# A change to a kernel

A Trainium2 kernel in raw Bass. Each change is traced through the code before it is run; then its result is given, and at the end why.

## The inputs

From the reference program:

~~~python
kernel_name = 'mk_gnn_ffn_d1_gnn_r32_6d5f16'
~~~

The reference program's inputs, by name, type and shape:

~~~text
x: float32 [3125, 256]
src: int32 [53125]
dst: int32 [53125]
L0_gnn_W1: float32 [256, 256]
L0_gnn_a1_src: float32 [4, 64]
L0_gnn_a1_dst: float32 [4, 64]
L0_gnn_b1: float32 [256]
L0_gnn_ln_g: float32 [256]
L0_gnn_ln_b: float32 [256]
L0_gnn_W2: float32 [256, 256]
L0_gnn_a2_src: float32 [1, 256]
L0_gnn_a2_dst: float32 [1, 256]
L0_gnn_b2: float32 [256]
L0_ffn_Wr: float32 [256, 8]
L0_ffn_br: float32 [8]
L0_ffn_ln_g: float32 [8, 256]
L0_ffn_ln_b: float32 [8, 256]
L0_ffn_W1: float32 [8, 256, 1024]
L0_ffn_b1: float32 [8, 1024]
L0_ffn_W2: float32 [8, 1024, 256]
L0_ffn_b2: float32 [8, 256]
~~~

## The kernel

This version passes the check below. Parts that the changes do not touch are left out, as marked.

~~~python
import numpy as np
import concourse.bass as bass
from concourse import mybir
from contextlib import ExitStack
P = 128
N, D = 3125, 256
HEADS, CH = 4, 64
E_IN = 53125
LOOPS = 625
EXPERTS, HID = 8, 1024
SLOPE, EPS = 0.2, 1e-5
NT = (N + P - 1) // P
LAST = N - (NT - 1) * P
NPAD = NT * P
ROWS = (E_IN + P - 1) // P
LOOP_ROWS = (LOOPS + P - 1) // P
EMPTY_ROW = ROWS + LOOP_ROWS
PAD_ROWS = EMPTY_ROW + 1
PAD_DST = 9999
WIN = 16
PER_TILE = P // WIN
NW = (N + WIN - 1) // WIN
NO_DST = NW * WIN
VISITS = 3
RUN = 32
KEYS = NT * WIN
SPAN = 3
WCOLS = NT * PER_TILE
W1T = HEADS * (CH + 1)
T1W = W1T + HEADS
W2T = D + 1
T2W = W2T + 1
GENW = W1T
SPREAD = 60.0
ND = 12
DW = ND * PER_TILE
B1 = ((0, 1),) + tuple((t, min(3, ND - t)) for t in range(1, ND, 3))
B2 = tuple((t, min(2, ND - t)) for t in range(0, ND, 2))
Q1, Q2 = len(B1) * NT, len(B2) * NT
PAIR = 5
PW = 2 * WIN
PAIRS = (NW - DW) // 2
EDGE_TILES = range(ND, NT)
GROUP_N, GROUP_V = (DW, PAIRS), (VISITS, PAIR)
GROUP_R = tuple(n * P // RUN for n in GROUP_V)
PER_STEP = 3
SLOTS1 = 3
SLOTS2 = 8
ROW_SLOTS = (3, 4)
W_AT, W_PAIR = SLOTS1 * HEADS * 384, PAIR * P
W2_AT = 3328
MAX_TILES = (2 * N + EXPERTS * (P - 1)) // P + EXPERTS - 1
SLOT_TILES = 96
CHOICE_ROWS = 2 * NPAD
SET = 5
FC = HID // P
XCHUNKS = (0, 6, 12, 18, NT)
BIG = 3.0e38
GCOLS = 424
GBATCH = GCOLS // 4
assert max(GROUP_N) <= P and DW * VISITS <= 512 and PAIR * P <= (PAD_ROWS - ROWS) * P
assert LOOP_ROWS <= ND and (NW - DW) % 2 == 0
assert MAX_TILES + NT + 1 <= SLOT_TILES
def windows_of(t):
    return [t * PER_TILE + i for i in range(PER_TILE) if t * PER_TILE + i < NW]
def visits_of(b):
    t0, k = B1[b]
    return [(w, v) for t in range(t0, t0 + k) for w in windows_of(t) for v in range(VISITS)]
FIRST_VISITS = visits_of(0)
N_FIRST = len(FIRST_VISITS)
VISITS_AT = {}
_u = N_FIRST
for _b in range(1, len(B1)):
    for _n, (_w, _v) in enumerate(visits_of(_b)):
        VISITS_AT.setdefault((_b - 1) * NT + _n // PER_STEP, []).append((_w, _v, _u))
        _u += 1
def last_pair(t):
    return min((t - ND + 1) * PER_TILE // 2, PAIRS) - 1
PAIR1 = [Q1 - 95 + p * 86 // PAIRS for p in range(PAIRS)]
PAIR2 = [3 + p * (Q2 - 15) // PAIRS for p in range(PAIRS)]
def at_step(steps):
    table = {}
    for n, q in enumerate(steps):
        table.setdefault(q, []).append(n)
    return table
PAIR1_AT, PAIR2_AT = at_step(PAIR1), at_step(PAIR2)
USES = [("window", w) for w in windows_of(0)]
for _q in range(Q1):
    USES += [("window", w) for w, v, u in VISITS_AT.get(_q, ()) if v == 0]
    USES += [("pair", p) for p in PAIR1_AT.get(_q, ())]
USE_OF = {_use: _n for _n, _use in enumerate(USES)}
class Group:
    def __init__(self, tiles, dense, end):
        self.tiles, self.dense, self.end = list(tiles), dense, end
def plan1():
    groups = [Group(range(t0, t0 + k), True, NT * (b + 1)) for b, (t0, k) in enumerate(B1)]
    for t in range(ND, NT, 2):
        tl = range(t, min(t + 2, NT))
        groups.append(Group(tl, False, PAIR1[last_pair(tl[-1])] + 8 * (2 - len(tl))))
    for g in groups:
        n = len(g.tiles)
        g.spread = [g.end + 1 + 2 * i for i in range(n)] if g.dense else []
        g.copy = [q + 2 for q in g.spread]
        g.norm = [q + 3 for q in g.spread] if g.dense else [g.end + 3 + i for i in range(n)]
        g.root = g.norm[-1] + 1
        g.refine = g.root + 1
    groups.sort(key=lambda g: g.refine)
    taken = [q for g in groups for q in g.spread]
    last = 0
    for g in groups:
        g.turn = []
        for i in range(len(g.tiles)):
            q = max(last + 2, g.refine + 1)
            while any(a - 2 < q < a + 3 for a in taken):
                q += 1
            g.turn.append(q)
            last = q
    return groups
def plan2():
    groups = [Group(range(t0, t0 + k), True, NT * (j + 1)) for j, (t0, k) in enumerate(B2)]
    groups += [Group([t], False, PAIR2[last_pair(t)] + 2) for t in EDGE_TILES]
    groups.sort(key=lambda g: g.end)
    last = turn = 0
    for g in groups:
        g.copy = []
        for i in range(len(g.tiles)):
            last = max(last + 1, g.end + 1 + 2 * i)
            g.copy.append(last)
        g.norm = [q + 1 for q in g.copy]
        g.root = g.norm[-1] + 1
        g.refine = g.root + 1
        g.turn = []
        for i in range(len(g.tiles)):
            turn = max(turn + 2, g.refine + 3)
            g.turn.append(turn)
    return groups
G1, G2 = plan1(), plan2()
ORDER1 = [t for g in G1 for t in g.tiles]
ORDER2 = [t for g in G2 for t in g.tiles]
E1 = {t: e for e, t in enumerate(ORDER1)}
E2 = {t: e for e, t in enumerate(ORDER2)}
ROOT1 = {id(g): n for n, g in enumerate(sorted(G1, key=lambda g: g.root))}
ROOTS2 = {(id(g), k): 4 + len(G1) + n + 1 for n, (_, g, k) in
          enumerate(sorted(((g.root + 2 * k, g, k) for g in G2 for k in range(2)), key=lambda a: (a[0], a[2], G2.index(a[1]))))}
END1 = max(g.turn[-1] for g in G1) + 8
END2 = max(g.turn[-1] for g in G2) + 8
def tiles_at(groups, what, q, late=0):
    return [(g, i, t) for g in groups for i, t in enumerate(g.tiles) if i < len(what(g)) and what(g)[i] + late == q]
SPREADS_BEFORE, TURNS_BEFORE = {}, {}
_a = _b = 0
for _q in range(END1):
    for _g, _i, _t in tiles_at(G1, lambda g: g.spread, _q):
        SPREADS_BEFORE["spread", _t], TURNS_BEFORE["spread", _t] = _a, _b
        _a += 1
    for _g, _i, _t in tiles_at(G1, lambda g: g.turn, _q):
        SPREADS_BEFORE["turn", _t], TURNS_BEFORE["turn", _t] = _a, _b
        _b += 1
ROWS_AT = {1 + 2 * _k: f"edge{_k}" for _k in range((len(EDGE_TILES) + 3) // 4)}
for _j in range(1, len(B2)):
    ROWS_AT[(_j - 1) * NT + 9] = _j
ROWS_OF, LOGITS_BEFORE, ROWS_BEFORE = {}, {}, {}
_a, _b = B1[0][1] + 1, 0
for _q in range(END2):
    if _q in ROWS_AT:
        ROWS_OF[_q], LOGITS_BEFORE["rows", _q] = _a, _b
        _a += 1
    for _g, _i, _t in tiles_at(G2, lambda g: g.turn, _q, 3):
        ROWS_BEFORE[_t] = _a
        _b += 1
VB2 = [B1[0][1]] + [ROWS_OF[(j - 1) * NT + 9] for j in range(1, len(B2))]
def build(nc, x, src, dst, g_w1, g_a1s, g_a1d, g_b1, g_lng, g_lnb, g_w2, g_a2s, g_a2d, g_b2,
          f_wr, f_br, f_lng, f_lnb, f_w1, f_b1, f_w2, f_b2, out):
    f32, i32, bf16, f16, u16 = (mybir.dt.float32, mybir.dt.int32, mybir.dt.bfloat16, mybir.dt.float16, mybir.dt.uint16)
    ALU, ACT, AX = mybir.AluOpType, mybir.ActivationFunctionType, mybir.AxisListType
    RED = bass.bass_isa.ReduceOp
    ds = bass.ds
    def dram(name, shape, dt=f32):
        return nc.dram_tensor(name, shape, dt, kind="Internal").ap()
    escr = dram("edge_runs", (PAD_ROWS * P, 1), i32)
    v_rows = dram("v_rows", (NT, HEADS, P))
    v_pairs = dram("v_pairs", (len(EDGE_TILES), P // PW, HEADS, PW))
    c_all = dram("counts_all", (2, NT, P, NT, P), u16)
    rows1 = dram("rows_1", (NPAD, T1W))
    rows2 = dram("rows_2", (NPAD, T2W))
    gen = dram("general_sums", (NPAD, GENW))
    xtab = dram("xtab", (NPAD, D))
    ytab = dram("ytab", (CHOICE_ROWS + P, D))
    with ExitStack() as ctx:
        def sb(name, shape, dt=f32):
            return ctx.enter_context(nc.sbuf_tensor(name, shape, dt))
        def sem(name):
            return ctx.enter_context(nc.semaphore(name))
        def sems(name, n):
            return [sem(f"{name}{k}") for k in range(n)]
        slots = sb("slots", [P, NT, T1W])
        h2t = sb("h2t", [P, NT, T2W])
        arena = sb("arena", [P, 12800])
        ring_a = sb("ring_a", [P, W_AT + 2 * W_PAIR])
        spare = sb("spare", [P, 2048])
        vbb = sb("vbb", [P, max(4224, 2560 + PAIR * T1W)])
        ohs = sb("ohs", [P, 4, VISITS, P], bf16)
        ohk = sb("ohk", [P, 8, KEYS], bf16)
        lo_s = sb("lo_s", [P, DW, VISITS], bf16)
        kk_s = sb("kk_s", [P, VISITS, DW])
        XB = sb("XB", [P, 2, 2, W1T])
        XE = sb("XE", [P, 2, 2, W1T])
        orow = sb("orow", [P, 5, D])
        xr = orow[:, 2:4, :]
        xn = sb("xn", [P, 4, D])
        xnT = sb("xnT", [P, 4, 2, P])
        st6 = sb("st6", [P, NT, 6])
        mv = sb("mv", [P, NT, 2])
        rstd = sb("rstd", [P, NT])
        vpe = sb("vpe", [P, NT])
        root = sb("root", [P, NT])
        rs1 = sb("rs1", [P, NT])
        rt2 = sb("rt2", [P, NT])
        tmp_c = sb("tmp_c", [P, NT])
        tmp_b = sb("tmp_b", [P, NT])
        rden = sb("rden", [P, 2, HEADS])
        es1 = sb("es1", [P, NT, HEADS])
        ed1 = sb("ed1", [P, NT, HEADS])
        es2 = h2t[:, :, W2T:W2T + 1]
        ed2 = sb("ed2", [P, NT, 1])
        p1 = sb("p1", [P, NT, HEADS])
        u1 = slots[:, :, W1T:T1W]
        v1 = sb("v1", [P, NT, HEADS])
        p2 = sb("p2", [P, NT, 1])
        pu2 = sb("pu2", [P, NT, 1])
        np2 = sb("np2", [P, NT, 1])
        v2 = sb("v2", [P, NT, 1])
        mm8 = sb("mm8", [P, 2 * HEADS])
        mx8 = sb("mx8", [2 * HEADS, 1])
        M8 = sb("M8", [P, 2 * HEADS])
        nm2 = sb("nm2", [P, 2])
        idx_e = sb("idx_e", [P, PAIRS * PAIR], i32)
        dst_e = sb("dst_e", [P, PAIRS * PAIR])
        hit = sb("hit", [P, PAIR * HEADS * PW])
        pe2 = sb("pe2", [P, 2, 2, PAIR])
        glx = sb("glx", [P, 16], i32)
        w1a = sb("w1a", [P, 2, D + 2 * HEADS])
        w2a = sb("w2a", [P, 2, D + 2])
        wr = sb("wr", [P, 2, EXPERTS])
        b1r = sb("b1r", [P, D])
        b2r = sb("b2r", [P, D])
        brr = sb("brr", [P, EXPERTS])
        vecs = sb("vecs", [P, P])
        cols = sb("cols", [P, 100])
        ident = sb("ident", [P, P])
        ones = sb("ones", [P, P])
        upper = sb("upper", [P, P])
        iota_i = ring_a[:, 0:KEYS].bitcast(i32)
        iota_w = sb("iota_w", [P, WCOLS])
        iota_p = iota_w[:, 0:P]
        iota_b = sb("iota_b", [P, P], bf16)
        iota_k = sb("iota_k", [P, KEYS], f16)
        wbase = sb("wbase", [P, WCOLS])
        part_i = sb("part_i", [P, 1], i32)
        part_f = sb("part_f", [P, 1])
        wb_p = sb("wb_p", [P, 2])
        edges = ring_a[:, 4 * 1024:4 * 1024 + 4 * ROWS]
        d_i, s_i, pk = (edges[:, k * ROWS:(k + 1) * ROWS].bitcast(i32) for k in range(3))
        d_f = edges[:, 3 * ROWS:4 * ROWS]
        pk_pad = sb("pk_pad", [P, 6], i32)
        dn_i = sb("dn_i", [P, 2], i32)
        ends_f = sb("ends_f", [P, 2])
        ends_i = sb("ends_i", [P, 2], i32)
        wfl = sb("wfl", [P, 2])
        wfk = sb("wfk", [P, SPAN])
        thk = sb("thk", [P, SPAN])
        cntk = sb("cntk", [P, SPAN])
        stw = sb("stw", [P, 4])
        r0_i = sb("r0_i", [P, 2], i32)
        r0_f = sb("r0_f", [P, 2])
        rows_i = sb("rows_i", [P, 2, max(GROUP_R)], i32)
        bad = sb("bad", [P, 4])
        fl_f = sb("fl_f", [P, 4])
        flags = sb("flags", [P, 2], i32)
        lg = sb("lg", [P, NT, EXPERTS])
        top = sb("top", [P, 2, NT])
        first = sb("first", [P, NT])
        gate = sb("gate", [P, 2, NT])
        valid = sb("valid", [P, NT])
        iota_m8 = sb("iota_m8", [P, EXPERTS])
        pos = sb("pos", [P, 2, NT])
        pos_i = sb("pos_i", [P, 2, NT], i32)
        pa = sb("pa", [P, 2, NT])
        pb = sb("pb", [P, 2, NT])
        pai = sb("pai", [P, 2, NT], i32)
        pbi = sb("pbi", [P, 2, NT], i32)
        cid = sb("cid", [P, 2, NT])
        cid_i = sb("cid_i", [P, 2, NT], i32)
        nt_i = sb("nt_i", [P, EXPERTS], i32)
        ntf = sb("ntf", [P, EXPERTS])
        ecum = sb("ecum", [P, EXPERTS])
        ebase = sb("ebase", [P, EXPERTS])
        etab = sb("etab", [P, 2, EXPERTS], i32)
        slot_g = sb("slot_g", [P, SLOT_TILES], i32)
        slot_s = vecs[:, 0:SLOT_TILES].bitcast(i32)
        gi = sb("gi", [P, 1], i32)
        si = sb("si", [P, 1], i32)
        arena_u = arena[:, :].bitcast(u16)
        C1 = [arena_u[:, (b % 2) * 9600:(b % 2) * 9600 + NT * k * P].rearrange("p (h n) -> p h n", h=NT) for b, (_, k) in enumerate(B1)]
        C2 = [arena_u[:, a:a + 6400].rearrange("p (t h n) -> p t h n", t=2, h=NT) for a in (9600, 0)]
        GL1 = [a.rearrange("p (k c) -> p k c", k=PAIR) for a in
               (arena[:, 9600:9600 + PAIR * T1W], arena[:, 11000:11000 + PAIR * T1W], vbb[:, 2560:2560 + PAIR * T1W])]
        GL2 = [arena[:, a:a + PAIR * T2W].rearrange("p (k c) -> p k c", k=PAIR) for a in (9600, 11000, 8000, 3200)]
        fw1 = [vbb[:, 2176:4224].rearrange("p (k n) -> p k n", k=2), arena[:, 5248:7296].rearrange("p (k n) -> p k n", k=2)]
        fw2 = [spare[:, :].rearrange("p (f n) -> p f n", f=FC),
               arena[:, 7296:9344].rearrange("p (f n) -> p f n", f=FC)]
        slots_f = slots[:, :, :].rearrange("p t c -> p (t c)")
        h2f = h2t[:, :, :].rearrange("p t c -> p (t c)")
        F, F2 = h2f[:, 600:600 + WCOLS], h2f[:, 800:800 + WCOLS]
        EC0, EC1 = GROUP_V[0] * P, GROUP_V[1] * P
        Gk = [h2f[:, 1000:1000 + EC0].bitcast(i32), h2f[:, 1000 + EC0:1000 + EC0 + EC1].bitcast(i32)]
        EDGE = 1000 + EC0 + EC1
        u_lo, u_hi, u_d = (h2f[:, EDGE + k * EC0:EDGE + (k + 1) * EC0].bitcast(i32) for k in range(3))
        f_lo, f_dl, f_v, f_kk = (h2f[:, EDGE + (3 + k) * EC0:EDGE + (4 + k) * EC0] for k in range(4))
        u_src, u_dst = (h2f[:, EDGE + k * EC1:EDGE + (k + 1) * EC1].bitcast(i32) for k in range(2))
        f_src, f_pdl, f_pv = (h2f[:, EDGE + (2 + k) * EC1:EDGE + (3 + k) * EC1] for k in range(3))
        junk = [arena[:, 8000 + k * ROWS:8000 + (k + 1) * ROWS] for k in range(SPAN + 1)]
        g_dl, g_ok = (arena[:, 8000 + k * GCOLS:8000 + (k + 1) * GCOLS] for k in range(2))
        S1 = [ring_a[:, k * HEADS * 384:(k + 1) * HEADS * 384] for k in range(SLOTS1)]
        S2 = [ring_a[:, k * 256:(k + 1) * 256] for k in range(SLOTS2)]
        W1 = [ring_a[:, W_AT + k * W_PAIR:W_AT + (k + 1) * W_PAIR].rearrange("p (e c) -> p e c", c=P) for k in range(2)]
        W2 = [ring_a[:, W2_AT + k * W_PAIR:W2_AT + (k + 1) * W_PAIR].rearrange("p (e c) -> p e c", c=P) for k in range(P // PW)]
        vb1 = vbb[:, 0:1536].rearrange("p (t h n) -> p t h n", h=HEADS, n=P)
        ve1 = [vbb[:, 1536 + k * 512:1536 + (k + 1) * 512] for k in range(2)]
        vb2 = [vbb[:, k * 256:(k + 1) * 256] for k in range(2)]
        ve2 = vbb[:, 512:512 + len(EDGE_TILES) * P]
        vT = F2[0:NT * HEADS, 0:P]
        Wg = ring_a[:, 0:NT * P].rearrange("p (s n) -> p s n", s=NT)
        OT = spare[:, 0:HEADS * 384].rearrange("p (h n) -> p h n", h=HEADS)
        Ct = spare[:, 0:1600].bitcast(u16).rearrange("p (s n) -> p s n", s=NT)
        gd_f, glo_f, ghi_f, gkk_f = (spare[:, k * GCOLS:(k + 1) * GCOLS] for k in range(4))
        a12 = spare[:, 0:4 * D].rearrange("p (l s c) -> p l s c", l=2, s=2)
        prod = spare[:, 4 * D:8 * D].rearrange("p (k s c) -> p k s c", k=2, s=2)
        ohb = h2f[:, 0:2 * NT * P].rearrange("p (k t n) -> p k t n", k=2, t=NT)
        oha = arena[:, 0:2 * NT * SLOT_TILES].rearrange("p (k t n) -> p k t n", k=2, t=NT)
        hid = ring_a[:, 0:HID].rearrange("p (f n) -> p f n", n=P)
        xg = ring_a[:, HID:HID + D]
        xeT = ring_a[:, HID + D:HID + 2 * D].rearrange("p (k n) -> p k n", k=2)
        ys = ring_a[:, HID + 2 * D:HID + 3 * D]
        yl = [arena[:, i * SET * 2 * D:(i + 1) * SET * 2 * D].rearrange("p (t c) -> p t c", t=SET) for i in range(NT // SET)]
        gb_u = orow[:, 0, 0:KEYS // 2].bitcast(u16).rearrange("p (h d) -> p h d", d=WIN)
        dst_g = [d_i, slots_f[:, 0:ROWS].bitcast(i32)]
        src_g = [s_i, slots_f[:, ROWS:2 * ROWS].bitcast(i32)]
        pk_g = [pk, slots_f[:, 2 * ROWS:3 * ROWS].bitcast(i32)]
        dl_g = [(g_dl, g_ok), (slots_f[:, 3 * ROWS:3 * ROWS + GCOLS], slots_f[:, 5 * ROWS:5 * ROWS + GCOLS])]
        lg2, ohm, cand, inc, pos_e = (ring_a[:, W2_AT + k * 200:W2_AT + (k + 1) * 200].rearrange("p (t e) -> p t e", e=EXPERTS) for k in range(5))
        slot_f, slot_e = (ring_a[:, W2_AT + 1400 + k * SLOT_TILES:W2_AT + 1400 + (k + 1) * SLOT_TILES] for k in range(2))
        oh = ring_a[:, W2_AT + 1000:W2_AT + 1400].rearrange("p (k t e) -> p k t e", k=2, e=EXPERTS)
        fb2 = vbb[:, 0:2 * D].rearrange("p (c n) -> p c n", c=2)
        edB = orow[:, 1, 0:P]
        diag = orow[:, 1, P:2 * P]
        gz = xr[:, 0, 0:NT]
        gl = xr[:, 0, 32:32 + NT]
        gm = xr[:, 0, 64:64 + NT]
        ge = xr[:, 0, 96:96 + NT]
        gmx = xr[:, 0, 128:129]
        gmy = xr[:, 0, 129:130]
        bank = [ctx.enter_context(nc.psum_tensor(f"bank{k}", [P, 512], f32)) for k in range(8)]
        HB = (0, 1, 4, 5)
        KEY_BANKS = ((0, 1), (6, 7))
        s_x = sems("x_loaded", 5)
        s_dst = sem("dst_loaded")
        s_srcl = sem("src_loaded")
        s_dn = sem("dst_next_loaded")
        s_w = sem("graph_weights_loaded")
        s_vec = sem("vectors_loaded")
        s_pool = sem("pool_constants")
        s_zero = sem("tail_zeroed")
        s_dve = sem("dve_chain")
        s_F = sem("window_counts_ready")
        s_st = sem("window_starts_summed")
        s_rows = sem("run_indices_ready")
        s_pk = sem("edges_packed")
        s_scr = sem("edges_written")
        s_rg = sems("edge_runs_gathered", 2)
        s_un = sem("edge_keys_ready")
        s_ut = sem("edge_keys_transposed")
        s_lk = sem("edge_keys_in_sbuf")
        s_gz = sem("general_sums_zeroed")
        s_vecT = sem("vectors_transposed")
        s_xn = sem("xn_ready")
        s_T = sem("tile_transposed")
        s_TS = sem("transposed_tile_in_sbuf")
        s_H = sem("tile_projected")
        s_HS = sem("projection_in_sbuf")
        s_HE = sem("scores_in_sbuf")
        s_var = sem("variances_ready")
        s_root = sem("roots_ready")
        s_m8 = sem("local_extremes")
        s_mT = sem("extremes_transposed")
        s_mx = sem("extremes_reduced")
        s_mb = sem("extremes_spread")
        s_em = sem("exponents_ready")
        s_ex = sem("weights_ready")
        s_fl = sem("flags_ready")
        s_vt = sem("v_table_ready")
        s_oh = sem("edge_onehots_ready")
        s_vis = sem("visits_summed")
        s_cw = sem("window_in_sbuf")
        s_dg = sem("extra_loops_added")
        s_cst = sems("counts_stored", 2)
        s_cld = sems("counts_loaded", 2)
        s_vT = sem("v_transposed")
        s_vTs = sem("v_transposed_in_sbuf")
        s_vd = sem("v_rows_written")
        s_vl = sem("v_rows_loaded")
        s_scl = sem("table_scaled")
        s_vb = sem("v_rows_spread")
        s_vbs = sem("v_rows_in_sbuf")
        s_r = sem("excess_ready")
        s_a = sem("weights_block_ready")
        s_mm = sem("step_summed")
        s_ot = sem("head_sums_in_sbuf")
        s_tr = sem("sums_transposed")
        s_xb = sem("sums_by_node_in_sbuf")
        s_gl = sems("general_sums_loaded", 2)
        s_xl = sems("x_tile_loaded", 2)
        s_ge1 = sems("general_edge_tile_loaded", 2)
        s_gl2 = sems("general_second_sums_loaded", 2)
        s_oe = sem("edge_tile_normalised")
        s_tab = sem("rows_1_stored")
        s_ht = sem("rows_2_stored")
        s_wz = sem("weight_columns_zeroed")
        s_ve = sems("edge_tile_v_rows_loaded", 2)
        s_g = sems("rows_gathered", 4)
        s_pw = sem("pair_weights_ready")
        s_pv = sem("pair_visits_summed")
        s_qd = sem("pair_sums_in_sbuf")
        s_pe = sem("pair_exponents_ready")
        s_on = sem("sums_normalised")
        s_xt = sems("tokens_written", 4)
        s_fw = sems("expert_weights_loaded", 2)
        s_gx = sem("gate_exponent_ready")
        s_ge = sem("gate_exp_done")
        s_ohm = sem("choices_ready")
        s_pre = sem("ranks_ready")
        s_ob = sem("slot_onehot_ready")
        s_ob2 = sem("slot_onehot_weighted")
        s_om = sem("slot_onehot_used")
        s_slot = sem("slots_ready")
        s_fwu = sem("expert_weights_used")
        s_gi = sem("token_indices_ready")
        s_xg = sem("tokens_gathered")
        s_xT = sem("tokens_transposed")
        s_xe = sem("expert_input_ready")
        s_h = sem("hidden_ready")
        s_hg = sem("hidden_activated")
        s_y = sem("expert_output_ready")
        s_ys = sem("expert_output_in_sbuf")
        s_sc = sem("results_scattered")
        s_yl = sems("results_loaded", NT // SET)
        s_o = sem("output_ready")
        s_out = sem("output_stored")
        s_all = sem("all_results_scattered")
        s_mark = sem("steps_marked")
        s_gch = sems("general_build_chain", 2)
        s_ged = sems("general_scores_in_sbuf", 2)
        s_gnode = sems("general_node_chain", 2)
        s_ge_in = sems("general_edges_in_and_counts_out", 2)
        s_go = sems("general_onehots_ready", 2)
        s_gv = sems("general_visits_summed", 2)
        s_gc = sems("general_window_free", 2)
        s_gct = sems("general_counts_in_and_sums_out", 2)
        s_gcr = sems("general_counts_ready", 2)
        s_gdi = sems("general_diag_ready", 2)
        s_geb = sems("general_scores_spread", 2)
        s_gmx = sems("general_max_local", 2)
        s_gma = sems("general_max_global", 2)
        s_gsh = sems("general_shifted", 2)
        s_gex = sems("general_exp_done", 2)
        s_gw = sems("general_weights_ready", 2)
        s_gsm = sems("general_tile_summed", 2)
        s_gxs = sems("general_tile_copied", 2)
        s_gen = sem("general_done")
        class Chain:
            def __init__(self, eng, sem_):
                self.eng, self.sem, self.n, self.i = eng, sem_, 0, None
            def link(self, ins):
                self.n += 1
                ins.then_inc(self.sem, 1)
                at = self.n if self.i is None else self.i * self.per + (self.n - self.first * self.per)
                self.eng.wait_ge(self.sem, at)
            def enter(self, i, first, per):
                self.i, self.first, self.per, self.start = i, first, per, self.n
            def leave(self, passes):
                assert self.n - self.start == self.per, (self.n - self.start, self.per)
                self.n = self.start + self.per * passes
                self.i = None
        def after(eng, sem_, value):
            if value > 0:
                eng.wait_ge(sem_, value)
        def slot_of(n):
            if n < PAIRS:
                k = n % ROW_SLOTS[0]
                return GL1[k], s_g[k], 16 * PAIR * (n // ROW_SLOTS[0] + 1)
            k = (n - PAIRS) % ROW_SLOTS[1]
            before = len(range(k, PAIRS, ROW_SLOTS[0])) if k < ROW_SLOTS[0] else 0
            return GL2[k], s_g[k], 16 * PAIR * (before + (n - PAIRS) // ROW_SLOTS[1] + 1)
        def block_of(t):
            return next(b for b, (t0, k) in enumerate(B1) if t0 <= t < t0 + k)
        def tiles1(b):
            return range(B1[b][0], B1[b][0] + B1[b][1])
        def bank_of(use):
            return bank[4 + USE_OF[use] % 2]
        def spread_of(g):
            return g.spread
        def copy_of(g):
            return g.copy
        def norm_of(g):
            return g.norm
        def turn_of(g):
            return g.turn
        def slice_of(g):
            return slice(g.tiles[0], g.tiles[-1] + 1)
        block = ctx.enter_context(nc.Block())
        @block.sync
        def _(sp):
# ... lines 522 to 540 left out
            def block_rows(b):
                t0, k = B1[b]
                sp.wait_ge(s_r, b * NT)
                sp.dma_start(vb1[:, 0:k, :, :].rearrange("p t h n -> p (t h n)"),
                             v_rows[t0:t0 + k].rearrange("t h n -> (t h n)").unsqueeze(0).partition_broadcast(P)).then_inc(s_vl, 16)
            def edge_tile_rows(t):
                if t - 2 >= ND:
                    sp.wait_ge(s_pw, last_pair(t - 2) + 1)
                sp.dma_start(ve1[t % 2], v_pairs[t - ND].rearrange("w h d -> (w h d)").unsqueeze(0).partition_broadcast(P)).then_inc(s_ve[t % 2], 16)
            def store_counts(b):
                for i, t in enumerate(tiles1(b)):
                    sp.wait_ge(s_cw, (t + 1) * PER_TILE)
                    if t < LOOP_ROWS:
                        sp.wait_ge(s_dg, t + 1)
                    sp.dma_start(c_all[0, t], C1[b][:, :, i * P:(i + 1) * P]).then_inc(s_cst[b % 2], 16)
            def load_counts(j):
                t0, k = B2[j]
                for i in range(k):
                    sp.dma_start(C2[j % 2][:, i, :, :], c_all[0, t0 + i]).then_inc(s_cld[j % 2], 16)
            edge_tile_rows(ND)
            edge_tile_rows(ND + 1)
# ... lines 562 to 567 left out
            for q in range(END1):
# ... lines 569 to 579 left out
                for t in EDGE_TILES:
                    if t >= ND + 2 and q == PAIR1[last_pair(t - 2)]:
                        edge_tile_rows(t)
                if q == (len(B1) - 1) * NT + 3:
# ... lines 584 to 586 left out
                    load_counts(0)
                if q == Q1:
                    sp.wait_ge(s_a, Q1)
                    load_counts(1)
                    sp.dma_start(fw1[0], f_w1[0].rearrange("(k p) n -> p k n", p=P)).then_inc(s_fw[0], 16)
# ... lines 592 to 597 left out
            for q in range(END2):
# ... lines 599 to 604 left out
                if q % NT == 0 and 0 < q // NT < len(B2) - 1:
                    sp.wait_ge(s_a, Q1 + q)
                    load_counts(q // NT + 1)
                if q == Q2:
                    sp.wait_ge(s_a, Q1 + Q2)
                    sp.dma_start(fb2[:, 0, :], f_b2[0:1, :].partition_broadcast(P)).then_inc(s_fw[0], 16)
                    sp.dma_start(fb2[:, 1, :], f_b2[1:2, :].partition_broadcast(P)).then_inc(s_fw[1], 16)
# ... lines 612 to 632 left out
        def _(pool):
# ... lines 634 to 650 left out
            def general_layer(layer, heads):
                with pool.Fori(0, NT) as t:
                    for h in range(heads):
                        with pool.Fori(0, P) as n:
                            at = t * (heads * P) + (h * P + n)
                            pool.wait_ge(s_gmx[layer], at + 1)
                            pool.sem_inc(s_mark, 1)
                            pool.partition_all_reduce(gmy, gmx, P, RED.max).then_inc(s_gma[layer], 1)
            def gather_rows(n, table, width):
                to, s_in, _ = slot_of(n)
                m = n % PAIRS
                before = n - ROW_SLOTS[n // PAIRS] if m >= ROW_SLOTS[n // PAIRS] else -1
                for k in range(PAIR):
                    after(pool, s_pv, before * PAIR + k + 1 if before >= 0 else 0)
                    pool.indirect_dma_start(to[:, k, 0:width], None, table,
                                            bass.IndirectOffsetOnAxis(idx_e[:, m * PAIR + k:m * PAIR + k + 1], 0)).then_inc(s_in, 16)
# ... lines 667 to 673 left out
            pool.wait_ge(s_lk, 2)
            for n in range(PAIRS):
                gather_rows(n, rows1, T1W)
            pool.wait_ge(s_mm, Q1 * HEADS)
            pool.wait_ge(s_pv, PAIRS * PAIR)
            pool.memset(ring_a[:, W2_AT:W2_AT + P // PW * W_PAIR], 0.0).then_inc(s_wz, 1)
            pool.wait_ge(s_ht, 16 * NT)
            for n in range(PAIRS, PAIRS + ROW_SLOTS[1]):
                gather_rows(n, rows2, T2W)
            pool.wait_ge(s_fl, 2)
# ... lines 684 to 686 left out
            pool.wait_ge(s_gen, 2)
            for n in range(PAIRS + ROW_SLOTS[1], 2 * PAIRS):
                gather_rows(n, rows2, T2W)
            for k in range(2):
# ... lines 691 to 698 left out
            def gather_tokens(g):
                pool.wait_ge(s_gi, g + 1)
                pool.sem_inc(s_mark, 1)
                pool.indirect_dma_start(xg, None, xtab, bass.IndirectOffsetOnAxis(gi[:, 0:1], 0)).then_inc(s_xg, 16)
            def scatter_results(n):
                pool.wait_ge(s_ys, n + 1)
                pool.sem_inc(s_mark, 1)
                pool.indirect_dma_start(ytab, bass.IndirectOffsetOnAxis(si[:, 0:1], 0), ys, None).then_inc(s_sc, 16)
# ... lines 707 to 717 left out
        def _(act):
# ... lines 719 to 738 left out
            def root_of(tiles, n):
                act.wait_ge(s_var, n)
                act.activation(root[:, tiles], vpe[:, tiles], ACT.Sqrt).then_inc(s_root, 1)
            def window_out(w):
                t = w // PER_TILE
                b = block_of(t)
                act.wait_ge(s_vis, (w + 1) * VISITS)
                if b >= 2 and w == B1[b][0] * PER_TILE:
                    act.wait_ge(s_a, (b - 1) * NT)
                    act.wait_ge(s_cst[b % 2], 16 * sum(B1[a][1] for a in range(b % 2, b - 1, 2)))
                i, wi = t - B1[b][0], w % PER_TILE
                act.activation(C1[b][:, :, i * P + wi * WIN:i * P + (wi + 1) * WIN],
                               bank_of(("window", w))[:, 0:KEYS].rearrange("p (h d) -> p h d", d=WIN), ACT.Copy).then_inc(s_cw, 1)
            def keys_out(g):
                act.wait_ge(s_ut, g + 1)
                n = GROUP_N[g]
                a, b = (bank[k][:, 0:GROUP_V[g] * n].rearrange("p (v w) -> p w v", w=n) for k in KEY_BANKS[g])
                if g == 0:
                    act.activation(lo_s[:, :, :], a, ACT.Copy)
                    act.activation(kk_s[:, :, :].rearrange("p v w -> p w v"), b, ACT.Copy).then_inc(s_lk, 1)
                else:
                    act.activation(idx_e[:, :].rearrange("p (w v) -> p w v", v=PAIR), a, ACT.Copy)
                    act.activation(dst_e[:, :].rearrange("p (w v) -> p w v", v=PAIR), b, ACT.Copy).then_inc(s_lk, 1)
# ... lines 762 to 783 left out
            def weights(layer, p, second, v, esm, edm, power):
                act.wait_ge(s_em, layer + 1)
                act.activation(v[:, :, :], edm, ACT.Exp, scale=SLOPE - 1.0).then_inc(s_ex, 1)
                act.activation(p[:, :, :], esm, ACT.Exp)
                act.activation(second, esm, ACT.Exp, scale=power).then_inc(s_ex, 1)
# ... lines 789 to 826 left out
            def sums_out(b):
                n = B1[b][1] * P
                after(act, s_tr, B1[b][0])
                for h in range(HEADS):
                    act.wait_ge(s_mm, ((b + 1) * NT - 1) * HEADS + h + 1)
                    act.activation(OT[0:CH + 1, h, 0:n], bank[h][0:CH + 1, 0:n], ACT.Copy).then_inc(s_ot, 1)
            def pair_out(p):
                t, k = ND + p // (P // PW), p % (P // PW)
                i = (t - ND) % 2
                act.wait_ge(s_pv, (p + 1) * PAIR)
                if k == 0:
                    after(act, s_oe, t - ND - 1)
                for h in range(HEADS):
                    ins = act.activation(XE[2 * WIN * k:2 * WIN * (k + 1), i, 0, h * (CH + 1):(h + 1) * (CH + 1)],
                                         bank_of(("pair", p))[2 * WIN * h:2 * WIN * (h + 1), h * (CH + 1):(h + 1) * (CH + 1)], ACT.Copy)
                ins.then_inc(s_qd, 1)
# ... lines 843 to 904 left out
            def hooks2(q):
                for g, i, t in tiles_at(G2, copy_of, q):
                    e = E2[t]
                    after(act, s_on, ND + e - 1)
                    if g.dense:
                        j = t // 2
                        act.wait_ge(s_mm, Q1 * HEADS + (j + 1) * NT)
                        sums = bank[(j % 2) * 2 + t % 2]
                    else:
                        act.wait_ge(s_pv, (PAIRS + last_pair(t) + 1) * PAIR)
                        sums = bank[4 + t % 2]
                    act.activation(XB[:, e % 2, 0, 0:W2T], sums[:, 0:W2T], ACT.Copy).then_inc(s_xb, 1)
# ... lines 917 to 925 left out
            def rows_out(n):
                act.wait_ge(s_vb, n + 1)
                what = next((what for q, what in ROWS_AT.items() if ROWS_OF[q] == n), 0)
                if isinstance(what, str):
                    k = int(what[-1])
                    m = len(EDGE_TILES[k * 4:k * 4 + 4]) * P
                    act.activation(ve2[:, k * 512:k * 512 + m], bank[7][:, 0:m], ACT.Copy).then_inc(s_vbs, 1)
                else:
                    m = B2[what][1] * P
                    act.activation(vb2[what % 2][:, 0:m], bank[7][:, 0:m], ACT.Copy).then_inc(s_vbs, 1)
            def exponents(p):
                n = PAIRS + p
                g, s_in, there = slot_of(n)
                act.wait_ge(s_in, there)
                after(act, s_pw, n - 1)
                act.activation(pe2[:, n % 2, 0, :], g[:, :, W2T], ACT.Exp, bias=nm2[:, 0:1])
                act.activation(pe2[:, n % 2, 1, :], g[:, :, W2T], ACT.Exp, bias=nm2[:, 1:2], scale=SLOPE).then_inc(s_pe, 1)
            rows_out(B1[0][1])
            q2 = 0
            for j, (t0, k) in enumerate(B2):
                for s in range(NT):
                    m = q2
                    if s == 0:
                        act.wait_ge(s_vbs, VB2[j] + 1)
                    after(act, s_mm, (Q1 * HEADS + m - SLOTS2 + 1) if m >= SLOTS2 else 0)
                    act.activation(S2[m % SLOTS2][:, 0:k * P], vb2[j % 2][:, 0:k * P], ACT.Relu,
                                   scale=pu2[:, s, 0:1], bias=np2[:, s, 0:1]).then_inc(s_r, 1)
# ... lines 953 to 983 left out
        def _(pe):
# ... lines 985 to 994 left out
            def wait_bank(use):
                n = USE_OF[use]
                if n >= 2:
                    kind, k = USES[n - 2]
                    if kind == "window":
                        pe.wait_ge(s_cw, k + 1)
                    else:
                        pe.wait_ge(s_qd, k + 1)
            def visit(w, v, u):
                if v == 0:
                    wait_bank(("window", w))
                pe.wait_ge(s_oh, u + 1)
                pe.matmul(bank_of(("window", w))[:, 0:KEYS], ohs[:, w % 4, v, :], ohk[:, u % 8, :], start=(v == 0), stop=(v == VISITS - 1)).then_inc(s_vis, 1)
            def keys_T(g):
                pe.wait_ge(s_un, g + 1)
                n = GROUP_N[g]
                for k, f in zip(KEY_BANKS[g], ((f_lo, f_kk), (f_src, f_pdl))[g]):
                    for v in range(GROUP_V[g]):
                        ins = pe.transpose(bank[k][:, v * n:(v + 1) * n], f[0:n, v * P:(v + 1) * P], ident[0:n, 0:n])
                ins.then_inc(s_ut, 1)
# ... lines 1015 to 1038 left out
            def extremes(layer, heads):
                pe.wait_ge(s_m8, layer + 1)
                pe.transpose(bank[6][0:2 * heads, 0:P], mm8[:, 0:2 * heads], ident[:, :]).then_inc(s_mT, 1)
                pe.wait_ge(s_mx, layer + 1)
                if layer == 0:
                    pe.matmul(bank[6][:, 272:276], ones[:, :], bad[:, :], start=True, stop=True)
                pe.matmul(bank[6][:, 256:256 + 2 * heads], mx8[0:2 * heads, 0:1].broadcast_to([2 * heads, P]),
                          ident[0:2 * heads, 0:2 * heads], start=True, stop=True).then_inc(s_mb, 1)
            def general_layer(layer, heads, table, width):
                with pe.Fori(0, NT) as t:
                    for h in range(heads):
                        pe.wait_ge(s_gdi[layer], t * heads + (h + 1))
                        pe.matmul(bank[0][:, 0:P], ones[:, :], diag, start=True, stop=True).then_inc(s_geb[layer], 1)
                        pe.wait_ge(s_gw[layer], t * heads + (h + 1))
                        for s in range(NT):
                            ins = pe.matmul(bank[1][:, h * width:(h + 1) * width], Wg[:, s, :], table(s, h), start=(s == 0), stop=(s == NT - 1))
                        ins.then_inc(s_gsm[layer], 1)
# ... lines 1056 to 1062 left out
                def columns(w, jj, start=False, stop=False):
                    pe.wait_ge(s_go[layer], w * GBATCH + jj + 1)
                    for k in range(4):
                        ins = pe.matmul(bank[4][:, 0:KEYS], ohs[:, k, 0, :], ohk[:, k, :], start=(start and k == 0), stop=(stop and k == 3))
                    ins.then_inc(s_gv[layer], 1)
# ... lines 1068 to 1085 left out
            def pair(n, width, weights_of, sums, start, stop):
                for k in range(PAIR):
                    pe.matmul(sums[:, 0:width], weights_of(k), slot_of(n)[0][:, k, 0:width],
                              start=(start and k == 0), stop=(stop and k == PAIR - 1)).then_inc(s_pv, 1)
            def edge_pair1(p):
                wait_bank(("pair", p))
                pe.wait_ge(s_pw, p + 1)
                pair(p, W1T, lambda k: W1[p % 2][:, k, :], bank_of(("pair", p)), True, True)
# ... lines 1094 to 1151 left out
            pe.wait_ge(s_cw, DW)
            pe.wait_ge(s_qd, PAIRS)
            with pe.If(wide2 > 0):
                general_build(1)
                general_layer(1, 1, lambda s, h: h2t[:, s, 0:W2T], W2T)
            def spread_rows(tiles):
                for i, t in enumerate(tiles):
                    ins = pe.matmul(bank[7][:, i * P:(i + 1) * P], v2[:, t, 0:1].broadcast_to([P, P]), ident[:, :], start=True, stop=True)
                ins.then_inc(s_vb, 1)
            def rows_at(q):
                if q in ROWS_AT:
                    what = ROWS_AT[q]
                    pe.wait_ge(s_vbs, ROWS_OF[q])
                    pe.wait_ge(s_HE, 2 * NT + LOGITS_BEFORE["rows", q])
                    if isinstance(what, str):
                        spread_rows(EDGE_TILES[int(what[-1]) * 4:int(what[-1]) * 4 + 4])
                    else:
                        spread_rows(range(B2[what][0], B2[what][0] + B2[what][1]))
            def edge_pair2(p):
                t, k = ND + p // (P // PW), p % (P // PW)
                if k == 0 and t - 2 >= ND:
                    pe.wait_ge(s_xb, ND + E2[t - 2] + 1)
                pe.wait_ge(s_pw, PAIRS + p + 1)
                pair(PAIRS + p, W2T, lambda m: W2[k][:, m, :], bank[4 + t % 2], k == 0, p == last_pair(t))
            def hooks2(q):
                for g, i, t in tiles_at(G2, turn_of, q):
# ... lines 1178 to 1194 left out
            for j, (t0, kt) in enumerate(B2):
                for s in range(NT):
                    if s == 0 and j >= 2:
                        pe.wait_ge(s_xb, ND + E2[B2[j - 2][0] + B2[j - 2][1] - 1] + 1)
                    pe.wait_ge(s_a, Q1 + q2 + 1)
                    for i in range(kt):
                        ins = pe.matmul(bank[(j % 2) * 2 + i][:, 0:W2T], S2[q2 % SLOTS2][:, i * P:(i + 1) * P], h2t[:, s, 0:W2T],
# ... lines 1202 to 1223 left out
            def tokens_T(g):
                pe.wait_ge(s_xg, g * 16 + 16)
                for k in range(2):
                    ins = pe.transpose(bank[2][:, k * P:(k + 1) * P], xg[:, k * P:(k + 1) * P], ident[:, :])
                ins.then_inc(s_xT, 1)
# ... lines 1229 to 1253 left out
        def _(v):
# ... lines 1255 to 1269 left out
            v.wait_ge(s_dst, 16)
            link(v.tensor_scalar(d_f[:, :], d_i[:, :], float(NO_DST), None, ALU.min))
            link(v.tensor_copy(ends_i[:, :], d_f[:, 0:ROWS:ROWS - 1]))
            link(v.tensor_scalar(ends_i[:, :], ends_i[:, :], 4, None, ALU.arith_shift_right))
# ... lines 1274 to 1320 left out
            def row_stats(source, tiles):
                for t in tiles:
                    ins = v.bn_stats(st6[:, t, :], source(t))
                link(ins)
                for t in tiles:
                    ins = v.bn_aggr(mv[:, t, :], st6[:, t, :])
                link(ins)
            def ask_root(tiles):
                link(v.tensor_scalar(vpe[:, tiles], mv[:, tiles, 1], EPS, None, ALU.add))
                v.sem_inc(s_var, 1)
            def refine(tiles, n):
                v.wait_ge(s_root, n)
                link(v.reciprocal(rstd[:, tiles], root[:, tiles]))
                link(v.tensor_tensor(tmp_c[:, tiles], rstd[:, tiles], rstd[:, tiles], ALU.mult))
                link(v.tensor_tensor(tmp_c[:, tiles], tmp_c[:, tiles], vpe[:, tiles], ALU.mult))
                link(v.tensor_scalar(tmp_c[:, tiles], tmp_c[:, tiles], -0.5, 1.5, ALU.mult, ALU.add))
                link(v.tensor_tensor(rstd[:, tiles], rstd[:, tiles], tmp_c[:, tiles], ALU.mult))
# ... lines 1338 to 1346 left out
            def score_columns(wa, layer, heads):
                for k in range(2):
                    for sd in range(2):
                        ins = v.tensor_tensor(prod[:, k, sd, :], wa[:, k, 0:D], a12[:, layer, sd, :], ALU.mult)
                link(ins)
                for sd in range(2):
                    ins = v.tensor_reduce(wa[:, :, D + sd * heads:D + (sd + 1) * heads],
                                          prod[:, :, sd, :].rearrange("p k (h c) -> p k h c", h=heads), AX.X, ALU.add)
                link(ins)
# ... lines 1356 to 1375 left out
            def unpack_pairs():
                v.wait_ge(s_rg[1], 16 * GROUP_R[1])
                v.wait_ge(s_ut, 1)
                r = slice(0, GROUP_N[1])
                e = Gk[1][r]
                v.tensor_scalar(u_src[r], e, 0xFFF, None, ALU.bitwise_and)
                link(v.tensor_scalar(u_dst[r], e, 12, None, ALU.logical_shift_right))
                v.tensor_copy(f_src[r], u_src[r])
                link(v.tensor_scalar(f_pdl[r], u_dst[r], wb_p[r, 1:2], None, ALU.subtract))
                v.sem_inc(s_un, 1)
            def onehots(w, k, u):
                if k == 0:
                    after(v, s_vis, (w - 3) * VISITS)
                    v.tensor_tensor(ohs[:, w % 4, :, :], iota_b[:, :].unsqueeze(1).broadcast_to([P, VISITS, P]),
                                    lo_s[:, w, :].unsqueeze(2).broadcast_to([P, VISITS, P]), ALU.is_equal)
                after(v, s_vis, u - 7)
                v.tensor_scalar(ohk[:, u % 8, :], iota_k[:, :], kk_s[:, k, w:w + 1], None, ALU.is_equal).then_inc(s_oh, 1)
# ... lines 1393 to 1414 left out
            def tables(layer, heads, es, ed, p, npv, vv):
                link(v.tensor_reduce(mm8[:, 0:heads], es[:, :, :].rearrange("p t h -> p h t"), AX.X, ALU.max))
                link(v.tensor_reduce(mm8[:, heads:2 * heads], es[:, :, :].rearrange("p t h -> p h t"), AX.X, ALU.min))
                link(v.tensor_scalar(mm8[:, heads:2 * heads], mm8[:, heads:2 * heads], -1.0, None, ALU.mult))
                v.sem_inc(s_m8, 1)
# ... lines 1420 to 1447 left out
            def general_build(layer):
                def at_once(ins, n):
                    ins.then_inc(s_gch[layer], 1)
                    v.wait_ge(s_gch[layer], n)
# ... lines 1452 to 1455 left out
                at_once(v.memset(ghi_f, 0.0), 3)
                v.tensor_scalar(gd_f[:, 0:ROWS], d_i[:, :], float(NO_DST), None, ALU.min)
                at_once(v.tensor_scalar(gd_f[:, ROWS:ROWS + LOOP_ROWS], glx[:, 8:8 + LOOP_ROWS], float(NO_DST), None, ALU.min), 4)
                n = 4
                for of, at in ((s_i[:, :], slice(0, ROWS)), (glx[:, 0:LOOP_ROWS], slice(ROWS, ROWS + LOOP_ROWS))):
# ... lines 1461 to 1467 left out
                def onehots_of(jj):
                    for k in range(4):
                        col = jj * 4 + k
                        lo = glo_f[:, col:col + 1] if isinstance(col, int) else glo_f[:, ds(col, 1)]
                        kk = gkk_f[:, col:col + 1] if isinstance(col, int) else gkk_f[:, ds(col, 1)]
                        v.tensor_scalar(ohs[:, k, 0, :], iota_b[:, :], lo, None, ALU.is_equal)
                        ins = v.tensor_scalar(ohk[:, k, :], iota_k[:, :], kk, None, ALU.is_equal)
                    ins.then_inc(s_go[layer], 1)
# ... lines 1476 to 1503 left out
                            def at_once(ins, k):
                                ins.then_inc(s_gnode[layer], 1)
                                v.wait_ge(s_gnode[layer], at * 6 + k)
# ... lines 1507 to 1529 left out
            def scale(t):
                row = slots[:, t, 0:W1T].rearrange("p (h c) -> p h c", c=CH + 1)
                v.tensor_tensor(row, row, p1[:, t, :].unsqueeze(2).broadcast_to([P, HEADS, CH + 1]), ALU.mult).then_inc(s_scl, 1)
            def onehots_at(q):
                for w, k, u in VISITS_AT.get(q, ()):
                    onehots(w, k, u)
            def hits(n, copies):
                p, m = n % PAIRS, copies * PW
                after(v, s_pw, n)
                o = hit[:, 0:PAIR * m]
                v.tensor_tensor(o.rearrange("p (e k d) -> p e k d", e=PAIR, k=copies),
                                iota_w[:, 1:1 + PW].unsqueeze(1).unsqueeze(1).broadcast_to([P, PAIR, copies, PW]),
                                dst_e[:, p * PAIR:(p + 1) * PAIR].unsqueeze(2).unsqueeze(2).broadcast_to([P, PAIR, copies, PW]), ALU.is_equal)
                return o.rearrange("p (e m) -> p e m", e=PAIR)
# ... lines 1544 to 1559 left out
            def pair_weights2(p):
                n = PAIRS + p
                t, k = ND + p // (P // PW), p % (P // PW)
                if p == 0:
# ... lines 1564 to 1572 left out
                def of_edge(a):
                    return a.unsqueeze(2).broadcast_to([P, PAIR, PW])
# ... lines 1575 to 1578 left out
            def hooks1(q):
                for g, i, t in tiles_at(G1, norm_of, q):
                    if g.dense:
                        v.wait_ge(s_xb, t + 1)
                        v.wait_ge(s_gl[t % 2], 16 * (t // 2 + 1))
                        X = XB[:, t % 2, ds(bad1, 1), :]
                        o, s_done = orow[:, i, :], s_on
                    else:
                        v.wait_ge(s_qd, last_pair(t) + 1)
                        v.wait_ge(s_ge1[i], 16 * ((t - ND) // 2 + 1))
                        X = XE[:, i, ds(bad1, 1), :]
                        o, s_done = orow[:, 3 + i, :], s_oe
                    X = X.rearrange("p o (h c) -> p (o h) c", c=CH + 1)
# ... lines 1592 to 1618 left out
            for b, (t0, k) in enumerate(B1):
                for s in range(NT):
                    if s == 0:
                        v.wait_ge(s_cw, (t0 + k) * PER_TILE)
                        for t in range(t0, min(t0 + k, LOOP_ROWS)):
                            m = min(P, LOOPS - t * P)
                            c = C1[b][0:m, t, (t - t0) * P:(t - t0 + 1) * P]
                            link(v.tensor_tensor(c, c, ident[0:m, :], ALU.add))
# ... lines 1627 to 1653 left out
            def hooks2(q):
                for g, i, t in tiles_at(G2, norm_of, q):
# ... lines 1656 to 1659 left out
                    X = XB[:, e % 2, ds(wide2, 1), 0:W2T].rearrange("p o c -> p (o c)")
# ... lines 1661 to 1694 left out
            for j, (t0, k) in enumerate(B2):
                for s in range(NT):
                    if s == 0:
                        v.wait_ge(s_cld[j % 2], 16 * sum(B2[a][1] for a in range(j % 2, j + 1, 2)))
                    q2 = j * NT + s
                    v.wait_ge(s_r, Q1 + q2 + 1)
                    a = S2[q2 % SLOTS2][:, 0:k * P].rearrange("p (t n) -> p t n", n=P)
                    v.scalar_tensor_tensor(a, a, p2[:, s, 0:1], C2[j % 2][:, 0:k, s, :], ALU.add, ALU.mult).then_inc(s_a, 1)
                    for p in PAIR2_AT.get(q2 + 1, ()):
                        pair_weights2(p)
# ... lines 1705 to 1708 left out
            def over_e(a):
                return a.unsqueeze(2).broadcast_to([P, NT, EXPERTS])
# ... lines 1711 to 1715 left out
            for k in range(2):
# ... lines 1717 to 1719 left out
                link(v.tensor_tensor(cand[:, :, :], cand[:, :, :], i8, ALU.mult))
                link(v.tensor_reduce(first[:, :], cand[:, :, :], AX.X, ALU.min))
                link(v.tensor_tensor(oh[:, k, :, :], over_e(first[:, :]), i8, ALU.is_equal))
                if k == 0:
# ... lines 1724 to 1777 left out
            def token_indices(g):
                v.tensor_copy(gi[:, :], slot_g[:, ds(g, 1)] if not isinstance(g, int) else slot_g[:, g:g + 1]).then_inc(s_gi, 1)
            def expert_input(g, e):
                v.wait_ge(s_xT, g + 1)
                for k in range(2):
                    gain, bias = ((cols[:, 64 + k:65 + k], cols[:, 80 + k:81 + k]) if isinstance(e, int) else
                                  (cols[:, ds(e * 2 + (64 + k), 1)], cols[:, ds(e * 2 + (80 + k), 1)]))
                    ins = v.tensor_scalar(xeT[:, k, :], bank[2][:, k * P:(k + 1) * P], gain, bias, ALU.mult, ALU.add)
                ins.then_inc(s_xe, 1)
            def results(g, c):
                v.wait_ge(s_y, g + 1)
                v.wait_ge(s_sc, g * 16 + 16)
                v.tensor_copy(si[:, :], slot_s[:, ds(g, 1)])
                v.tensor_tensor(ys, bank[3][:, 0:D], fb2[:, c, :], ALU.add).then_inc(s_ys, 1)
# ... lines 1792 to 1827 left out
_INS = ['x', 'src', 'dst', 'L0_gnn_W1', 'L0_gnn_a1_src', 'L0_gnn_a1_dst', 'L0_gnn_b1', 'L0_gnn_ln_g', 'L0_gnn_ln_b',
        'L0_gnn_W2', 'L0_gnn_a2_src', 'L0_gnn_a2_dst', 'L0_gnn_b2', 'L0_ffn_Wr', 'L0_ffn_br', 'L0_ffn_ln_g',
        'L0_ffn_ln_b', 'L0_ffn_W1', 'L0_ffn_b1', 'L0_ffn_W2', 'L0_ffn_b2']
def edge_rows(a, spare, loops):
    rows = np.full((PAD_ROWS * P,), spare, a.dtype)
    rows[:E_IN] = a
    rows[ROWS * P:ROWS * P + LOOPS] = loops
    return rows.reshape(PAD_ROWS, P)
def kernel(**inputs):
# ... lines 1837 to 1841 left out
    for name in _INS:
# ... lines 1843 to 1846 left out
        args.append(nc.dram_tensor(f"in_{name}", a.shape, mybir.dt.from_np(a.dtype), kind="ExternalInput").ap())
    out = nc.dram_tensor("out_x", (N, D), mybir.dt.float32, kind="ExternalOutput").ap()
# ... lines 1849 to 1852 left out
~~~

## The check

Each version is built for the chip and then run in the instruction-level simulator with its race detector on. The run must end, and the outputs must be finite and agree with the reference within bounds. A version can fail by a data race, a semaphore race, a deadlock, NaN or inf, wrong values, a read of memory that it has not written, or a refusal by the build. The simulator fills memory that was never written with NaN and refuses most reads of bytes that still belong to an earlier tile.

## Change 1, to the kernel above

~~~diff
--- before.py
+++ after.py
@@ -34,7 +34,7 @@
 SPREAD = 60.0
 ND = 12
 DW = ND * PER_TILE
-B1 = ((0, 1),) + tuple((t, min(3, ND - t)) for t in range(1, ND, 3))
+B1 = tuple((t, min(3, ND - t)) for t in range(0, ND, 3))
 B2 = tuple((t, min(2, ND - t)) for t in range(0, ND, 2))
 Q1, Q2 = len(B1) * NT, len(B2) * NT
 PAIR = 5
@@ -76,7 +76,7 @@
         _u += 1
 def last_pair(t):
     return min((t - ND + 1) * PER_TILE // 2, PAIRS) - 1
-PAIR1 = [Q1 - 95 + p * 86 // PAIRS for p in range(PAIRS)]
+PAIR1 = [27 + p * 70 // PAIRS for p in range(PAIRS)]
 PAIR2 = [3 + p * (Q2 - 15) // PAIRS for p in range(PAIRS)]
 def at_step(steps):
     table = {}
@@ -84,7 +84,7 @@
         table.setdefault(q, []).append(n)
     return table
 PAIR1_AT, PAIR2_AT = at_step(PAIR1), at_step(PAIR2)
-USES = [("window", w) for w in windows_of(0)]
+USES = [("window", w) for t in range(B1[0][0], B1[0][0] + B1[0][1]) for w in windows_of(t)]
 for _q in range(Q1):
     USES += [("window", w) for w, v, u in VISITS_AT.get(_q, ()) if v == 0]
     USES += [("pair", p) for p in PAIR1_AT.get(_q, ())]
~~~

### Trace

1. Hunks in diff order.
 - `B1`: from blocks (0,1),(1,3),(4,3),(7,3),(10,2) to (0,3),(3,3),(6,3),(9,3). It alters `len(B1)` from 5 to 4, `Q1` from 125 to 100, `C1`, `FIRST_VISITS`, `VISITS_AT`, `G1`, `VB2`, and the counts on `s_a`, `s_r`, `s_mm`, `s_cst`.
 - `PAIR1`: steps 30 to 114 become 27 to 95; it touches `PAIR1_AT`, the edge groups and the `s_pw`/`s_pv` timing.
 - `USES`: seeded with every window of block 0, which alters the alternation of banks 4 and 5.

2. Shapes. NT = 25, NW = 196, DW = 96, PAIRS = 50. A block of 3 tiles needs 25*3*128 = 9600 u16 in `C1`. Blocks 0 and 2 take `arena_u` 0 to 9600; blocks 1 and 3 take 9600 to 19200. `GL1[0]` begins at float 9600, u16 19200, so the views do not meet. `vb1` has 1536 = 3*4*128 columns, enough for three tiles.

3. Does the first block still order its windows? `FIRST_VISITS` holds 3*8*3 = 72 visits, windows 0 to 23. The seed of `USES` gives numbers 0 to 23, so `wait_bank` for window 2 finds window 0 and waits `s_cw` 1; window 23 finds 21 and waits 22. `onehots` waits `s_vis` (w-3)*3 for `ohs` and u-7 for `ohk`, independent of block size. The loops that issue `FIRST_VISITS` are left out. The printed portions agree.

4. Later visits. Block 1 has 72 visits at three a step, so steps 0 to 23; block 2, steps 25 to 48; block 3, steps 50 to 73. Each ends before its block begins at 25, 50 and 75. `window_out(72)` in block 3 waits `s_a` 50 and `s_cst[1]` 16*3, so block 1 has been read and stored before `C1[3]` is written. That handover closes with `act.wait_ge(s_a, (b - 1) * NT)` and the wait on `s_cst[b % 2]` after it.

5. Extra loops: LOOP_ROWS = 5, so tiles 0, 1, 2 are in block 0 and 3, 4 in block 1. `store_counts` waits `s_dg` t+1, and the addition loop follows tile order. The numbers fit.

6. Pair timing: pair 0 at 27, pair 25 at 62, pair 49 at 27+68 = 95, below 100. `USE_OF` is built from the same tables, and `wait_bank` accepts mixed windows and pairs. The body of `pair_weights1` is left out; no printed count contradicts this.

7. What else lives in the count regions at the end of layer 1? `C2` is `for a in (9600, 0)`: `C2[0]` occupies u16 9600 to 16000, `C2[1]` 0 to 6400. In the earlier plan the last block, b = 4, sat at 0, so the upper half was free from step 100, when block 3 had finished. Now the last block is b = 3, in the upper half, 9600 to 19200.

8. When is `C2[0]` filled? SP: `if q == (len(B1) - 1) * NT + 3:` gives q = 78, then `load_counts(0)`, with tiles (0,2) of `B2`. Its DMAs write `C2[0][:, i, :, :]`, u16 9600 to 12800 and 12800 to 16000. Block 3 is consumed at steps 75 to 99: row s of `C1[3]` is u16 9600+384s to 9600+384(s+1). At step 78, s = 3, offset 10752; row 16 ends at 16128. So rows about 3 to 16 remain unread and lie in the bytes that the DMA writes.

9. Could a wait hold it off? Lines 584 to 586 are left out. The step formula is that of a point just after the next-to-last block; the separate branch `if q == Q1:` has `sp.wait_ge(s_a, Q1)` only before `load_counts(1)`, which takes the lower half. `load_counts` has no wait of its own. Nothing printed puts the `C2[0]` load behind `s_a` 100, the last read of `C1[3]`. Block 3's stores of tiles 9 to 11, issued from the same region, also read it, and nothing printed waits for them before the load.

10. Remaining place: `fw1[0]` at step 100 covers `GL1[2]`, last read by pair 47 at step 92. ACT's excess steps wait on earlier matmuls by `S1` reuse, so step 100's `s_a` stands well behind it; the margin shrinks but stays.

11. Forecast: the parity of the last block has flipped, so the early count load lands on counts still being multiplied. DVE reads and SP's DMA writes meet without order, and the detector should report that before wrong sums reach the output. An unseen SP wait that covers those reads is the likely escape.

Verdict before the run: it fails with a data race (chance of passing: 6 in 100).

### Result

The version failed with a data race.

~~~text
RaceCondition: Single-core race (core 0)
READ(arena) without proper synchronization with prior op WRITE(arena) that updates counts_loaded0 to 16, but this READ only waited on counts_loaded0 >= 0. The prior op is SDMA packets on HWDGE queue of SP (qSPDynamicHW) engines 0,1,2,3,4,5,6,7,8,9,10,11,12,13,14,15 (#105 on engine 0).
Prior Instruction I-259 :  SP DMACopy wait:S[weights_block_ready]>=75 out=[dt.uint16@arena_set+9600:[[25600, 128], [1, 3200]]] in=[dt.uint16@counts_all_set:[[3200, 128], [1, 3200]]] queue=qSPDynamicHW mode=Copy oob_is_err=True cce_op=AluOpType.bypass single_packet=False ant_dge_precooked=True  update:S[counts_loaded0]+=16
Current Instruction I-11839 : DVE TensorScalarPtr wait:S[excess_ready]>=81 out=[dt.float32@ring_a_set+3072:[[5888, 128], [1, 1536]]] in=[dt.float32@ring_a_set+3072:[[5888, 128], [1, 1536]], 1, dt.uint16@arena_set+11520:[[25600, 128], [0, 4], [1, 384]]] op0=AluOpType.max reverse0=False op1=AluOpType.mult reverse1=False apply_transpose=False is_tensor_scalar_addr=False is_scalar_tensor_tensor=True is_tensor_tensor_scan=False negate_second_output=False  update:S[weights_block_ready]++1
~~~

## Trying a fix

Step 8 found it: I-259 is SP's load into `arena_u` 9600, printed with the wait `s_a` 75; I-11839, DVE's step 80, reads `C1[3]` at 11520. The repair tried here orders the load after `s_a` 100; the `q == Q1` branch already waits there without stalling SP's remaining `edge_tile_rows`.

~~~diff
--- before.py
+++ after.py
@@ -585,7 +585,7 @@
                         sp.wait_ge(s_cst[par], 16 * sum(B1[b][1] for b in range(par, len(B1), 2)))
                     sp.wait_ge(s_a, (len(B1) - 1) * NT)
-                    load_counts(0)
                 if q == Q1:
                     sp.wait_ge(s_a, Q1)
+                    load_counts(0)
                     load_counts(1)
                     sp.dma_start(fw1[0], f_w1[0].rearrange("(k p) n -> p k n", p=P)).then_inc(s_fw[0], 16)
~~~

Both count loads now follow `s_a` 100, the last read of `C1[3]`, and the totals on `s_cld` stay the same. DVE needs them only in the second layer, so the later load blocks nothing. The remaining risk lies after step 80, which the failed run never passed: edge tile 23 now turns at 108, between the last block's spreads and turns, and left-out hooks must follow that order. A pass is likely. Chance of passing: 80 in 100.

The patched version passed the check.

The run confirms that moving `load_counts(0)` behind `sp.wait_ge(s_a, Q1)` cures the fault in the simulator; the patched version was not run on a chip. It gives up the overlap of that load with the last block. The forecast's "the last read of `C1[3]`" holds for DVE's multiplies only: `store_counts` also reads that half, and SP waits for those stores earlier, at q = 78, in the `s_cst[par]` wait that the patch shows as context and keeps.

## Why change 1 failed

The rule is that a later tenant of a buffer waits for the last reader of the half that it takes, and here the guard was placed by block number. `C1` alternates halves by `(b % 2) * 9600`, while `C2` is pinned at `(9600, 0)`. Before the change an odd count of blocks put the last one at 0, so the early load took a half already multiplied.

The message frames the fault as a read that did not wait for the DMA. The order that the code needs is the reverse, since a multiply that waited for the load would read layer-2 counts. The sums on the chip could be wrong, since the multiply can take layer-2 counts in place of block 3's.

The trace in hindsight. The trace's forecast of a data race was right. Steps 7 to 9 decided it: parity, then the byte overlap, then the missing wait.

Step 8 is false in "rows about 3 to 16 remain unread": SP's q = 78 is not DVE's step 78. The message gives release at count 75, and the printed wait before it that may reach further into DVE's steps is `s_pw` 36, in `edge_tile_rows(22)` at q = 76. That wait may order the first row or two, since the place of pair 35 in DVE's loop is left out; nothing printed orders the rows from there to 16 with the two DMAs, and row 5 is the one reported.

Step 9 rested on left-out lines; the message settles the wait on `s_a` as 75, not 100. Its doubt about block 3's stores is met by the wait on `s_cst[par]`, which the patch prints as context: for `par` 1 it counts all six stores of blocks 1 and 3 before either version's load. Line 584, which should hold the loop over `par`, is still not printed.

Step 10's "ACT's excess steps wait on earlier matmuls by `S1` reuse" rests on left-out lines, the printed reuse wait being layer 2's for `S2`.

To carry over. When the number of blocks in a two-half buffer changes, recompute which half the last block occupies, and check that a later tenant at a fixed offset waits for the last readers of the half that it takes, on every engine or queue that reads it.
